# A change to a kernel

A Trainium2 kernel in raw Bass. Each change is traced through the code before it is run; then its result is given, and at the end why.

## The inputs

The reference program's inputs, by name, type and shape:

~~~text
x: float32 [50000, 128]
src: int32 [25000]
dst: int32 [25000]
edge_attr_10: float32 [25000, 10]
edge_weight: float32 [25000]
L0_gnn_W1_l: float32 [128, 128]
L0_gnn_b1_l: float32 [128]
L0_gnn_W1_r: float32 [128, 128]
L0_gnn_W2_l: float32 [128, 128]
L0_gnn_b2_l: float32 [128]
L0_gnn_W2_r: float32 [128, 128]
L1_gnn_Wq: float32 [128, 128]
L1_gnn_bq: float32 [128]
L1_gnn_Wk: float32 [128, 128]
L1_gnn_bk: float32 [128]
L1_gnn_Wv: float32 [128, 128]
L1_gnn_bv: float32 [128]
L1_gnn_We: float32 [10, 128]
L1_gnn_Wskip: float32 [128, 128]
L1_gnn_bskip: float32 [128]
L1_gnn_Wbeta: float32 [384, 1]
L1_gnn_gn_w: float32 [128]
L1_gnn_gn_b: float32 [128]
L1_gnn_gn_ms: float32 [128]
L1_gnn_W1: float32 [128, 512]
L1_gnn_b1: float32 [512]
L1_gnn_W2: float32 [512, 128]
L1_gnn_b2: float32 [128]
L2_gnn_W0: float32 [128, 256]
L2_gnn_b0: float32 [256]
L2_gnn_W1: float32 [256, 256]
L2_gnn_b1: float32 [256]
L2_gnn_Wl: float32 [256, 128]
L2_gnn_bl: float32 [128]
L2_gnn_g0: float32 [256]
L2_gnn_be0: float32 [256]
L2_gnn_g1: float32 [256]
L2_gnn_be1: float32 [256]
L3_gnn_W: float32 [128, 128]
L3_gnn_b: float32 [128]
~~~

## The kernel

This version passes the check below. Parts that the changes do not touch are left out, as marked.

~~~python
import concourse.bass as bass
from concourse import mybir
from contextlib import ExitStack
F32 = mybir.dt.float32
BF16 = mybir.dt.bfloat16
I32 = mybir.dt.int32
ALU = mybir.AluOpType
ACT = mybir.ActivationFunctionType
AX = mybir.AxisListType
P = 128
D = 128
N_NODES, N_EDGES = 50000, 25000
NB = 4
TILE = NB * P
TILES = -(-N_NODES // TILE)
NODES = TILES * TILE
LAST = N_NODES - (TILES - 1) * TILE
EB = -(-N_EDGES // P)
EDGES = EB * P
EROWS = EDGES + P
GB = 7
BATCHES = EB // GB
EBATCH = 4
ETILE = EBATCH * P
ETILES = EB // EBATCH
# ... lines 26 to 28 left out
HEADS, HC = 8, 16
HID = 256
FF = 512
BIG = 3.0e38
EPS = 1e-5
BROW = {"b1l": (0, 128), "b2l": (128, 128), "skip": (256, 129), "ffn2": (388, 128),
# ... lines 35 to 41 left out
def ds(a, n):
    return bass.ds(a, n)
# ... lines 44 to 47 left out
class Chain:
    def __init__(self, eng, sem, per):
        self.eng, self.sem, self.per = eng, sem, per
    def begin(self, step):
        self.base, self.n = step * self.per, 0
    def resume(self, step, n):
        self.base, self.n = step * self.per, n
    def link(self, ins):
        self.n += 1
        assert self.n <= self.per
        ins.then_inc(self.sem, 1)
        self.eng.wait_ge(self.sem, self.base + self.n)
    def mark(self, ins):
        self.n += 1
        assert self.n <= self.per
        ins.then_inc(self.sem, 1)
# ... lines 64 to 69 left out
def setup_phase(nc, C, A):
    ctx = ExitStack()
    with ctx:
        def sb(name, shape, dt=F32):
            return ctx.enter_context(nc.sbuf_tensor("p0_" + name, shape, dt))
        def sem(name):
            C.sems.append(ctx.enter_context(nc.semaphore("p0_" + name)))
            return C.sems[-1]
        dst_i = sb("dst_i", [P, EB], I32)
        tau_i = sb("tau_i", [P, EB], I32)
        blk_i = sb("blk_i", [P, EB], I32)
        tau_f = sb("tau_f", [P, EB])
        blk_f = sb("blk_f", [P, EB])
        oh_t = sb("oh_t", [P, 28, TILES], BF16)
        oh_b = sb("oh_b", [P, EB, NB], BF16)
# ... lines 85 to 92 stand in the diff
        ceil_j = sb("ceil_j", [TILES, NB], I32)
        rt = sb("rt", [TILES, 2])
        upper = sb("upper", [TILES, TILES])
        quant = sb("quant", [TILES, 7])
        endc = sb("endc", [TILES, 1])
# ... lines 98 to 121 left out
        wskT = sb("wskT", [P, D])
        gbc = sb("gbc", [P, 2, HID])
        tmpk = sb("tmpk", [P, STEPS])
        pcnt = ctx.enter_context(nc.psum_tensor("p0_pcnt", [TILES, NB], F32))
# ... lines 126 to 142 left out
        split_in = sem("split_in")
        block = ctx.enter_context(nc.Block())
        GRP = 28
        NG = EB // GRP
        @block.sync
# ... lines 148 to 158 stand in the diff
                (C.wg0[:, :], A.gW0), (C.wg1[:, :, :], A.gW1.rearrange("(c p) o -> p c o", p=P)),
                (C.wgl[:, :, :], A.gWl.rearrange("(c p) o -> p c o", p=P)),
# ... lines 161 to 167 stand in the diff
                sp.dma_start(brow[:, at:at + D], src).then_inc(loaded_c, 16)
            for n, src in enumerate((A.gb0, A.gb1, A.gbe0, A.gbe1)):
                sp.dma_start(brow2[:, n, :], src).then_inc(loaded_c, 16)
            sp.dma_start(gbc[:, 0, :], A.gg0.partition_broadcast(P)[:, 0, :]).then_inc(loaded_c, 16)
            sp.dma_start(gbc[:, 1, :], A.gg1.partition_broadcast(P)[:, 0, :]).then_inc(loaded_c, 16)
            sp.dma_start(wbc[:, 0, :], A.wbeta_a.partition_broadcast(P)[:, 0, :]).then_inc(loaded_c, 16)
            sp.dma_start(wbc[:, 1, :], A.wbeta_c.partition_broadcast(P)[:, 0, :]).then_inc(loaded_c, 16)
            sp.dma_start(wcols[:, 0:1], A.wbeta_b_col).then_inc(loaded_c, 16)
            sp.dma_start(wcols[:, 1:2], A.wbeta_c_col).then_inc(loaded_c, 16)
            sp.dma_start(bskc[:, :], A.bskip_col).then_inc(loaded_c, 16)
            sp.wait_ge(made, 7)
            for m, w in ((C.msg, D), (C.msga, D + HEADS), (C.msg2, HID)):
                sp.dma_start(m[EDGES:EROWS, :], zrow[:, 0:w]).then_inc(zeroed, 16)
            sp.dma_start(C.msgx[EDGES:EROWS, :], minus1[:, :]).then_inc(zeroed, 16)
# ... lines 182 to 189 left out
            sp.wait_ge(loaded_w, 16 * C.n_w)
            sp.wait_ge(zeroed, 64)
        @block.gpsimd
        def _(pool):
            nc.gpsimd.iota(iota_i[:, :], pattern=[[1, TILE]], base=0, channel_multiplier=0).then_inc(made, 1)
            nc.gpsimd.iota(pidx_i[:, :], pattern=[[0, 1]], base=0, channel_multiplier=1).then_inc(made, 1)
            nc.gpsimd.memset(C.ident[:, :], 0.0).then_inc(made, 1)
            nc.gpsimd.memset(onesf[:, :], 1.0).then_inc(made, 1)
            nc.gpsimd.memset(zrow[:, :], 0.0).then_inc(made, 1)
            nc.gpsimd.memset(minus1[:, :], -1.0).then_inc(made, 1)
            nc.gpsimd.memset(C.gate[:, :], 1.0).then_inc(made, 1)
            pool.wait_ge(made, 7)
            pool.affine_select(out=C.ident[:, :], in_=C.ident[:, :], compare_op=ALU.not_equal, fill=1.0,
                               base=0, pattern=[[-1, P]], channel_multiplier=1).then_inc(made, 1)
            nc.gpsimd.memset(C.ones3[:, :], 1.0).then_inc(made, 1)
            nc.gpsimd.memset(C.ext[:, :, 0:1], 1.0).then_inc(made, 1)
        @block.vector
        def _(dve):
# ... lines 208 to 250 left out
            dve.sem_inc(sel_ready, 1)
            dve.wait_ge(pe_made, 2)
            L(V.tensor_copy(quant_sb[:, :], psel[:, :]))
            dve.sem_inc(quant_ready, 1)
# ... lines 255 to 284 left out
            dve.wait_ge(loaded_w, 16 * C.n_w)
            inv = float((1.0 + EPS) ** -0.5)
            for n, name in enumerate(("gcn0", "gcn1")):
                at = BROW[name][0]
                b2 = brow[:, at:at + HID]
                L(V.scalar_tensor_tensor(b2, gbc[0:1, n, :], inv, brow2[:, n, :], ALU.mult, ALU.mult))
                L(V.tensor_tensor(b2, b2, brow2[:, 2 + n, :], ALU.add))
            L(V.scalar_tensor_tensor(C.wg0[:, :], gbc[:, 0, :], inv, C.wg0[:, :], ALU.mult, ALU.mult))
            for c in range(2):
                L(V.scalar_tensor_tensor(C.wg1[:, c, :], gbc[:, 1, :], inv, C.wg1[:, c, :], ALU.mult, ALU.mult))
# ... lines 295 to 303 stand in the diff
            L(V.tensor_copy(C.wsk[:, D:D + 1], pu[:, 0:1]))
            L(V.tensor_copy(brow[:, 256 + D:257 + D], pu[0:1, 1:2]))
            L(V.memset(brow[:, 385:388], 0.0))
            for n in range(3):
                L(V.tensor_copy(bsplit[:, n, :], brow[:, :]))
                L(V.tensor_tensor(brow[:, :], brow[:, :], bsplit[:, n, :], ALU.subtract))
            dve.sem_inc(split_ready, 1)
        @block.tensor
        def _(pe):
            pe.wait_ge(block_oh, 1)
            for g in range(NG):
                pe.wait_ge(oh_made, g + 1)
                for j in range(GRP):
                    e = g * GRP + j
                    mm = nc.tensor.matmul(pcnt[:, :], oh_t[:, j, :], oh_b[:, e, :], start=(e == 0), stop=(e == EB - 1))
                mm.then_inc(oh_used, 1)
# ... lines 320 to 329 left out
KINDS = {
# ... lines 331 to 338 left out
def conv_phase(nc, C, kind, gather_from, msgs, node_from, result):
    cfg = KINDS[kind]
    F, W, AW, widths = cfg["F"], cfg["W"], cfg["AW"], cfg["tiles"]
# ... lines 342 to 350 left out
    ctx = ExitStack()
    with ctx:
        def sb(name, shape, dt=F32):
            return ctx.enter_context(nc.sbuf_tensor(f"{kind}_{name}", shape, dt))
        def ps(name, shape):
            return ctx.enter_context(nc.psum_tensor(f"{kind}_{name}", shape, F32))
        def sem(name):
            C.sems.append(ctx.enter_context(nc.semaphore(f"{kind}_{name}")))
            return C.sems[-1]
        gbuf = sb("gbuf", [P, 2, GB, W if F else 1])
        idx = sb("idx", [P, 2, GB], I32)
# ... lines 362 to 379 left out
        prod = sb("prod", [P, U, NB, D]) if kind == "attn" else None
# ... lines 381 to 390 left out
        paced, stores_paced = sem("paced"), sem("stores_paced")
        idx_ready = sem("idx_ready")
        gathered = C.gathered.get(kind)
        rows_in = C.rows_in.get(kind)
# ... lines 395 to 397 left out
        gated = [sem(f"gated{c}") for c in range(4)]
# ... lines 399 to 413 left out
        block = ctx.enter_context(nc.Block())
        def trips(eng):
            return eng.value_load(C.trips[0:1, 0:1], min_val=TILES // U, max_val=(STEPS - 4) // U)
        def step_loop(eng, body, after=None):
# ... lines 418 to 479 left out
                def body(i, k):
                    s = U * i + k
                    if not (isinstance(i, int) and i == 0):
                        pool.wait_ge(post_chain, LP * (s - 2))
                    pool.wait_ge(acc_chain, LA * (s + 1))
                    nc.gpsimd.tensor_tensor(prod[:, k, :, :], feat[:, k, :, :],
                                            C.wo_bc[:, :].unsqueeze(1).to_broadcast([P, NB, D]), ALU.mult)\
                        .then_inc(helper, 1)
                    pool.wait_ge(tile_in[k], 16 * (i + 1))
                    nc.gpsimd.tensor_tensor(y[:, k, :, :], feat[:, k, :, :], tile0[:, k, :, :], ALU.add)\
                        .then_inc(helper, 1)
# ... lines 491 to 529 left out
        def _(dve):
            V = nc.vector
            a, p = Chain(dve, acc_chain, LA), Chain(dve, post_chain, LP)
            def make_onehot(i, k):
# ... lines 534 to 548 left out
                ins = V.tensor_tensor(oh, iota, tab.unsqueeze(2).to_broadcast([P, NB, P]), ALU.is_equal)
                if gcn:
# ... lines 551 to 553 left out
                    ins = V.tensor_tensor(oh, oh, wt.unsqueeze(2).to_broadcast([P, NB, P]), ALU.mult)
# ... lines 555 to 619 left out
            def finish_post(i, k):
# ... lines 621 to 624 left out
                elif kind == "gcn3":
# ... lines 626 to 631 left out
                    for b in range(NB):
                        ins = V.scalar_tensor_tensor(y[:, k, b, :], u[:, b, :], small[:, k, 7, b:b + 1],
# ... lines 634 to 637 left out
                else:
# ... lines 639 to 642 left out
                    for b in range(NB):
                        ins = V.scalar_tensor_tensor(hrow[:, k, b, :], xd[:, k, b, :], small[:, k, 2, b:b + 1],
# ... lines 645 to 659 left out
            def body(i, k):
                make_onehot(*ahead(i, k, 2))
                accumulate(*ahead(i, k, 1))
                if norm and not (isinstance(i, int) and i == k == 0):
                    finish_post(*ahead(i - 1, k, U - 1))
                if LP:
                    post(i, k)
                if kind == "attn":
                    finish_post(i, k)
                if kind == "attn" and not (isinstance(i, int) and i == k == 0):
                    graph_stats(*ahead(i - 1, k, U - 1))
# ... lines 671 to 792 left out
        def _(act):
# ... lines 794 to 866 left out
            def store(i, k):
                s = U * i + k
                node = load_row(act, s, 4, 1, (TILES - 1) * TILE)[0]
                pi, pk = ahead(i - 1, k, U - 1)
# ... lines 871 to 874 left out
                if kind == "attn":
                    act.sem_inc(stores_paced, 1)
# ... lines 877 to 882 left out
            def body(i, k):
# ... lines 884 to 887 left out
                stored = not (isinstance(i, int) and i == 0 and k < 2)
# ... lines 889 to 918 left out
            def after(n, m):
                finish(m, U - 1)
                store(m, U - 2)
                store(m, U - 1)
                for k in range(U):
# ... lines 924 to 938 stand in the diff
            return ctx.enter_context(nc.sbuf_tensor("es_" + name, shape, dt))
        def ps(name, shape):
            return ctx.enter_context(nc.psum_tensor("es_" + name, shape, F32))
# ... lines 942 to 1065 stand in the diff
            V.tensor_scalar(C.dinv[:, :], C.deg[:, :], 1.0, 0.0, ALU.add, ALU.is_gt)
            V.tensor_scalar(dg[:, 0, :], C.deg[:, :], 1.0, 1e-30, ALU.add, ALU.max).then_inc(deg_chain, 2)
            dve.wait_ge(deg_root, 1)
# ... lines 1069 to 1192 stand in the diff
    with ctx:
        def sb(name, shape, dt=F32):
            return ctx.enter_context(nc.sbuf_tensor("ff_" + name, shape, dt))
        def ps(name, shape):
            return ctx.enter_context(nc.psum_tensor("ff_" + name, shape, F32))
        def sem(name):
            C.sems.append(ctx.enter_context(nc.semaphore("ff_" + name)))
            return C.sems[-1]
        hl = sb("hl", [P, LAST])
        hT = sb("hT", [P, 2, TILE])
        x1 = sb("x1", [P, 2, NB, D])
# ... lines 1204 to 1215 left out
        py = ps("py", [P, NB, D])
# ... lines 1217 to 1224 left out
        block = ctx.enter_context(nc.Block())
# ... lines 1226 to 1235 left out
        def _(sp):
            sp.dma_start(hl[:, :], C.hT[:, (TILES - 1) * TILE:N_NODES]).then_inc(hl_in, 16)
            def load_h(i, q):
                sp.dma_start(hT[:, q, :], C.hT[:, ds((2 * i + q) * TILE, TILE)]).then_inc(hT_in[q], 16)
            def load_x(i, q):
                sp.dma_start(x1[:, q, :, :], rows_tile(C.x1, 2 * i + q)).then_inc(x1_in[q], 16)
# ... lines 1242 to 1244 left out
            def body(i, q, new, first, last):
                t = 2 * i + q
                final = isinstance(i, int) and i == TILES // 2 - 1
                if not final:
                    sp.wait_ge(hn_ready, t + 1)
                    load_h(i + 1, q)
                    sp.wait_ge(chain_s, LP * t + 1)
                    load_x(i + 1, q)
                sp.wait_ge(x2_ready, t + 1)
                sp.dma_start(rows_tile(C.x2, t), x2[:, q, :, :]).then_inc(x2_out[q], 16)
                sp.wait_ge(x2s_ready, t + 1)
                sp.dma_start(rows_tile(C.x2s, t), x2s[:, q, :, :]).then_inc(x2_out[q], 16)
# ... lines 1257 to 1260 left out
        def _(pe):
            T = nc.tensor
# ... lines 1263 to 1270 left out
            def down(i, q, first):
# ... lines 1272 to 1275 left out
                for b in range(NB):
# ... lines 1277 to 1280 left out
                    for c in range(FC):
                        mm = T.matmul(py[:, b, :], g[:, q, c, nodes], C.wf2[:, c, :], start=False, stop=(c == FC - 1))
                mm.then_inc(y_ps, 1)
            up(0, 0, True)
            def body(i, q, new, first, last):
                if not last:
                    up(i + (q + 1) // 2, (q + 1) % 2, False)
                down(i, q, first)
            tiles(pe, body)
        @block.scalar
        def _(act):
# ... lines 1292 to 1301 left out
            def rows(i, q, new):
# ... lines 1303 to 1307 left out
                for b in range(NB):
                    ins = S.activation(x2[:, q, b, :], y[:, q, b, :], ACT.Identity,
                                       bias=small[:, q, 3, b:b + 1], scale=small[:, q, 2, b:b + 1])
                ins.then_inc(x2_ready, 1)
            gelu(0, 0, True)
            def body(i, q, new, first, last):
                if not last:
                    gelu(i + (q + 1) // 2, (q + 1) % 2, new and q == 0)
                rows(i, q, new)
            tiles(act, body)
        @block.vector
        def _(dve):
# ... lines 1320 to 1363 left out
        def _(pool):
# ... lines 1365 to 1374 left out
            def body(i, q, new, first, last):
                t = 2 * i + q
                pool.wait_ge(chain_s, LP * t + 5)
                if not new:
                    pool.wait_ge(x2_ready, t - 1)
                nc.gpsimd.tensor_tensor(small[:, q, 2, :], small[:, q, 0, :], half_pow[:, :], ALU.pow)\
                    .then_inc(root_s, 1)
                scaled(i, q, new)
            tiles(pool, body)
def clear_semaphores(nc, sems):
    nums = sorted(s.num for s in sems)
    with nc.Block() as block:
        @block.sync
        def _(sp):
            at = 0
            for n in range(1, len(nums) + 1):
                if n == len(nums) or nums[n] != nums[n - 1] + 1:
                    sp.sem_clear(range(nums[at], nums[n - 1] + 1))
                    at = n
def build(nc, A, out):
    ctx = ExitStack()
    C = Names()
# ... lines 1397 to 1411 stand in the diff
        C.ext = keep("ext", [P, EB, 3])
        C.keep, C.base = keep("keep", [P, STEPS]), keep("base", [P, STEPS])
        C.meta, C.trips = keep("meta", [1, META * STEPS], I32), keep("trips", [1, 2], I32)
        C.dst_tab, C.w_tab = keep("dst_tab", [P, NB * STEPS]), keep("w_tab", [P, NB * STEPS])
        C.inv_cnt, C.deg, C.dinv = (keep(n, [P, NB * TILES]) for n in ("inv_cnt", "deg", "dinv"))
        C.gstats = keep("gstats", [P, 6 * TILES])
        def scratch(name, shape):
            return nc.dram_tensor("scratch_" + name, shape, F32, kind="Internal").ap()
        C.bounce = scratch("bounce", (7, STEPS))
        C.msgx, C.msg = scratch("msgx", (EROWS, 131)), scratch("msg", (EROWS, D))
        C.msga, C.msg2 = scratch("msga", (EROWS, D + HEADS)), scratch("msg2", (EROWS, HID))
# ... lines 1423 to 1436 stand in the diff
            lambda: conv_phase(nc, C, "gcn2", C.g1s, C.msg2, (C.g1s,), C.z),
            lambda: conv_phase(nc, C, "gcn3", C.z, C.msg, (C.z, C.x2), C.x3),
            lambda: conv_phase(nc, C, "pool", C.x3, C.msg, (C.x3,), out),
        ]
# ... lines 1441 to 1447 stand in the diff
            clear_semaphores(nc, C.sems)
def layout(inputs):
    import numpy as np
    g = {k: np.asarray(v) for k, v in inputs.items()}
# ... lines 1452 to 1457 stand in the diff
        "x": np.concatenate([g["x"], np.zeros((NODES - N_NODES, D), np.float32)]),
# ... lines 1459 to 1471 stand in the diff
        "wbeta_b_col": g["L1_gnn_Wbeta"][D:2 * D], "wbeta_c_col": g["L1_gnn_Wbeta"][2 * D:3 * D],
        "gn_w": g["L1_gnn_gn_w"][:, None], "gn_b": g["L1_gnn_gn_b"][:, None], "gn_ms": g["L1_gnn_gn_ms"][:, None],
        "fW1": g["L1_gnn_W1"], "fb1": g["L1_gnn_b1"].reshape(FF // P, P).T, "fW2": g["L1_gnn_W2"],
        "fb2": g["L1_gnn_b2"][None],
# ... lines 1476 to 1482 left out
def kernel(**inputs):
# ... lines 1484 to 1488 left out
    A = Names(**{
# ... lines 1490 to 1495 left out
~~~

## The check

Each version is built for the chip and then run in the instruction-level simulator with its race detector on. The run must end, and the outputs must be finite and agree with the reference within bounds. A version can fail by a data race, a semaphore race, a deadlock, NaN or inf, wrong values, a read of memory that it has not written, or a refusal by the build. The simulator fills memory that was never written with NaN and refuses most reads of bytes that still belong to an earlier tile. The race detector takes semaphore waits and drains, with what follows from them, as order. Queue order serves between TensorE's matmuls and transposes, except in the row-tile case below; on another engine it does not order a compute instruction's write after an earlier compute instruction's read, whatever the distance. It also counts as data races, when nothing orders them, two engines on one PSUM bank and 32-partition quadrant, reads included; two matmuls from different row tiles of one tiling mode into one bank and quadrant; and two Pool instructions in which different Q7 cores both read or both write the same 16 partitions, the cores being counted from each operand's start partition. A wait on an engine's compute instruction covers its earlier compute instructions. Most reads of SBUF or PSUM bytes last written under another tensor's name are refused, padding included.

## Change 1, to the kernel above

~~~diff
--- before.py
+++ after.py
@@ -85,8 +85,6 @@
         iota_i = sb("iota_i", [P, TILE], I32)
         pidx_i = sb("pidx_i", [P, 1], I32)
         pidx = sb("pidx", [P, 1])
-        head_i = sb("head_i", [P, 1], I32)
-        head_f = sb("head_f", [P, 1])
         cnt = sb("cnt", [TILES, NB])
         ceil_f = sb("ceil_f", [TILES, NB])
         ceil_i = sb("ceil_i", [TILES, NB], I32)
@@ -148,11 +146,9 @@
         def _(sp):
             sp.dma_start(dst_i[:, :], A.dst_cols).then_inc(loaded_dst, 16)
             for dst, src in (
-                (C.src_sb[:, :], A.src_cols), (C.dst_sb[:, :], A.dst_cols),
+                (C.src_sb[:, :], A.src_cols),
                 (C.w1l[:, :], A.W1lT), (C.w1r[:, :], A.W1rT), (C.w2l[:, :], A.W2lT), (C.w2r[:, :], A.W2rT),
-                (C.wq[:, :], A.Wq), (C.wk[:, :], A.Wk), (C.wv[:, :], A.Wv),
-                (C.wek[0:10, :], A.We), (C.wek[10:11, :], A.bk), (C.wev[0:10, :], A.We), (C.wev[10:11, :], A.bv),
-                (C.bq[:, :], A.bq), (C.wsk[:, 0:D], A.Wskip), (wskT[:, :], A.WskipT),
+                (C.wq[:, :], A.Wq), (C.wsk[:, 0:D], A.Wskip), (wskT[:, :], A.WskipT),
                 (C.gnw[:, :], A.gn_w), (C.gnb[:, :], A.gn_b), (C.gnms[:, :], A.gn_ms),
                 (C.wf1[:, :], A.fW1), (C.bf1[:, :], A.fb1),
                 (C.wf2[:, :, :], A.fW2.rearrange("(c p) o -> p c o", p=P)),
@@ -161,7 +157,7 @@
                 (C.wp[:, :], A.pW), (C.bl_bc[:, :], A.gbl.partition_broadcast(P)[:, 0, :]),
             ):
                 sp.dma_start(dst, src).then_inc(loaded_w, 16)
-            C.n_w = 27
+            C.n_w = 19
             sp.dma_start(w_sb[:, :], A.w_cols).then_inc(loaded_c, 16)
             for name, src in (("b1l", A.b1l), ("b2l", A.b2l), ("skip", A.bskip), ("ffn2", A.fb2), ("pool", A.pb)):
                 at = BROW[name][0]
@@ -295,9 +291,6 @@
             L(V.tensor_tensor(C.wo_bc[:, :], wbc[:, 0, :], wbc[:, 1, :], ALU.add))
             L(V.tensor_tensor(dcol[:, :], wcols[:, 0:1], wcols[:, 1:2], ALU.subtract))
             dve.sem_inc(dcol_ready, 1)
-            L(V.tensor_scalar(head_i[:, :], pidx_i[:, :], 4, None, ALU.logical_shift_right))
-            L(V.tensor_copy(head_f[:, :], head_i[:, :]))
-            L(V.tensor_scalar(C.headw[:, :], C.iota[:, 0:HEADS], head_f[:, :], float(HC) ** -0.5, ALU.is_equal, ALU.mult))
             L(V.tensor_copy(C.ext[:, :, 1], w_sb[:, :]))
             L(V.tensor_copy(C.ext[:, :, 2], dst_i[:, :]))
             dve.wait_ge(pe_made, 3)
@@ -924,15 +917,12 @@
                     act.wait_ge(out_in[k], 16 * n)
                     act.sem_inc(stores_paced, 1)
             step_loop(act, body, after)
-def batches(eng, body):
-    for q in range(2):
-        body(0, q, True, q == 0)
-    with eng.Fori(1, ETILES // 2) as i:
-        for q in range(2):
-            body(i, q, False, False)
-    body(ETILES // 2, 0, False, False)
-def edge_scores_phase(nc, C, A):
-    B, W = EBATCH, ETILE
+def edge_phase(nc, C, A):
+    JT = 4
+    NT = EB // JT
+    JM = 7
+    NM = EB // JM
+    GR, MR = 3, 3
     ctx = ExitStack()
     with ctx:
         def sb(name, shape, dt=F32):
@@ -942,124 +932,157 @@
         def sem(name):
             C.sems.append(ctx.enter_context(nc.semaphore("es_" + name)))
             return C.sems[-1]
-        idx = sb("idx", [P, 2, 2, B], I32)
-        gx = sb("gx", [P, 2, 2, B, D])
-        gT = sb("gT", [P, 2, B, P])
-        ea = sb("ea", [11, 2, W])
-        dT = sb("dT", [HEADS, 2, W + 2], I32)
-        q_sb = sb("q_sb", [P, W])
-        prod = sb("prod", [P, W])
-        v_sb = sb("v_sb", [P, 2, B, D])
-        al = sb("al", [HEADS, 2, W])
-        cut = sb("cut", [HEADS, 2, W])
-        fm = sb("fm", [HEADS, 2, W])
-        dg = sb("dg", [P, 2, NB * TILES])
-        pX = [ps("pX0", [P, B, P]), ps("pX1", [P, B, P])]
-        pq, pk, pv, pa = ps("pq", [P, W]), ps("pk", [P, W]), ps("pv", [P, B, D]), ps("pa", [HEADS, W])
-        gated = [sem("gated0"), sem("gated1")]
-        ones_made, idx_ready = sem("ones_made"), sem("idx_ready")
-        gathered = C.gathered["scores"]
-        rows_in = [sem("rows_in0"), sem("rows_in1")]
-        stored = [sem("stored0"), sem("stored1")]
-        x_ps, xT_ready = sem("x_ps"), sem("xT_ready")
-        kq_ps, v_ps = sem("kq_ps"), sem("v_ps")
-        q_ready, prod_ready = sem("q_ready"), sem("prod_ready")
-        a_ps, a_ready = sem("a_ps"), sem("a_ready")
-        v_ready = sem("v_ready")
-        cut_made, fm_ready = sem("cut_made"), sem("fm_ready")
+        src, dst = sb("src", [P, EB], I32), sb("dst", [P, EB], I32)
+        near = sb("near", [P, 2, EB], I32)
+        bq_bc = sb("bq_bc", [P, D])
+        wkv, wekv = sb("wkv", [P, 2 * D]), sb("wekv", [11, 2 * D])
+        gx = sb("gx", [P, GR, 2, JT, D])
+        xT = sb("xT", [P, 2, 2, JT, P])
+        ea = sb("ea", [11, 2, JT * P])
+        q_sb = sb("q_sb", [P, JT, D])
+        prod = sb("prod", [P, JT, D])
+        v = sb("v", [P, EB, D])
+        al = sb("al", [P, HEADS, EB])
+        fm = sb("fm", [P, HEADS, EB])
+        mx = sb("mx", [P, HEADS, EB])
+        cut = sb("cut", [P, 2, EB])
+        cut_all = sb("cut_all", [P, HEADS, EB])
+        through = sb("through", [P, 2, HEADS])
+        throughT = sb("throughT", [HEADS, 2, P])
+        spare = q_sb[:, :, :].rearrange("p j d -> p (j d)")
+        first = spare[:, 0:HEADS]
+        run = spare[0:HEADS, HEADS:HEADS + P + 1]
+        MW = JM * (D + HEADS)
+        assert MR * MW <= GR * 2 * JT * D and 2 * NB * TILES <= HEADS * EB
+        msg = gx[:, :, :, :, :].rearrange("p k c j f -> p (k c j f)")[:, 0:MR * MW]\
+            .rearrange("p (k j f) -> p k j f", k=MR, j=JM)
+        dg = mx[:, :, :].rearrange("p h j -> p (h j)")[:, 0:2 * NB * TILES].rearrange("p (c n) -> p c n", c=2)
+        pX = [ps("pxs", [P, JT, P]), ps("pxd", [P, JT, P])]
+        pkv = [ps("pkv_" + "ab"[q], [P, JT, 2 * D]) for q in range(2)]
+        pq = [ps("pq_" + "ab"[q], [P, JT, D]) for q in range(2)]
+        loaded, ones_made = sem("loaded"), sem("ones_made")
+        gathered = [sem(f"gathered{k}") for k in range(GR)]
+        ea_in = [sem("ea_in0"), sem("ea_in1")]
+        x_ps, xT_ready, kv_ps, q_ps = sem("x_ps"), sem("xT_ready"), sem("kv_ps"), sem("q_ps")
+        q_ready, prod_ready, alpha_ready, v_ready = sem("q_ready"), sem("prod_ready"), sem("alpha_ready"), sem("v_ready")
         deg_chain, deg_root = sem("deg_chain"), sem("deg_root")
+        cut_chain, cut_ps = sem("cut_chain"), sem("cut_ps")
+        max_chain, turned, dif_ready, ex_ready = sem("max_chain"), sem("turned"), sem("dif_ready"), sem("ex_ready")
+        msg_ready, den_ready = sem("msg_ready"), sem("den_ready")
+        stored = [sem(f"stored{k}") for k in range(MR)]
         block = ctx.enter_context(nc.Block())
+        N_LOAD = 9
+        @block.sync
+        def _(sp):
+            for to, of in (
+                (src[:, :], A.src_pm), (dst[:, :], A.dst_pm),
+                (near[:, 0, :], A.dst_prev_pm), (near[:, 1, :], A.dst_next_pm),
+                (bq_bc[:, :], A.bq_row.partition_broadcast(P)[:, 0, :]),
+                (wkv[:, 0:D], A.Wk), (wkv[:, D:2 * D], A.Wv),
+                (wekv[:, 0:D], A.Wek), (wekv[:, D:2 * D], A.Wev),
+            ):
+                sp.dma_start(to, of).then_inc(loaded, 16)
+            sp.wait_ge(ones_made, 1)
+            for n in range(NT):
+                if n >= 2:
+                    sp.wait_ge(kv_ps, n - 1)
+                sp.dma_start(ea[0:10, n % 2, :], A.ea_pm[:, n * JT * P:(n + 1) * JT * P]).then_inc(ea_in[n % 2], 16)
+            rows = C.msga[0:EDGES, :].rearrange("(p j) f -> p j f", j=EB)
+            for m in range(NM):
+                sp.wait_ge(msg_ready, m + 1)
+                sp.wait_ge(den_ready, m + 1)
+                sp.dma_start(rows[:, m * JM:(m + 1) * JM, :], msg[:, m % MR, :, :]).then_inc(stored[m % MR], 16)
+            for k in range(MR):
+                sp.wait_ge(stored[k], 16 * ((NM - 1 - k) // MR + 1))
         @block.gpsimd
         def _(pool):
             nc.gpsimd.memset(ea[:, :, :], 1.0).then_inc(ones_made, 1)
-            def body(i, q, new, first):
-                n = 2 * i + q
-                if not new:
-                    pool.wait_ge(x_ps, 2 * (n - 1))
-                nc.gpsimd.tensor_copy(idx[:, q, 0, :], C.src_sb[:, ds(n * B, B)]).then_inc(idx_ready, 1)
-                nc.gpsimd.tensor_copy(idx[:, q, 1, :], C.dst_sb[:, ds(n * B, B)]).then_inc(idx_ready, 1)
-                pool.wait_ge(idx_ready, 2 * n + 2)
-                if not new:
-                    pool.wait_ge(gated[q], i)
-                nc.gpsimd.tensor_tensor(C.gate_out[:, q:q + 1], C.gate[:, :], C.gate[:, :], ALU.mult)\
-                    .then_inc(gated[q], 1)
-                for c in range(2):
-                    for j in range(B):
+            pool.wait_ge(loaded, 16 * N_LOAD)
+            for n in range(NT):
+                if n >= GR:
+                    pool.wait_ge(x_ps, 2 * (n - GR + 1))
+                for c, idx in ((0, src), (1, dst)):
+                    for j in range(JT):
+                        at = n * JT + j
                         pool.indirect_dma_start(
-                            out=gx[:, q, c, j, :], out_offset=None, in_=C.x1[:, :],
-                            in_offset=bass.IndirectOffsetOnAxis(ap=idx[:, q, c, j:j + 1], axis=0))\
-                            .then_inc(gathered[q], 16)
-            batches(pool, body)
-        @block.sync
-        def _(sp):
-            sp.wait_ge(ones_made, 1)
-            def body(i, q, new, first):
-                n = 2 * i + q
-                if not new:
-                    sp.wait_ge(v_ps, n - 1)
-                    sp.wait_ge(fm_ready, n - 1)
-                sp.dma_start(ea[0:10, q, :], A.ea_rows[:, ds(n * W, W)]).then_inc(rows_in[q], 16)
-                sp.dma_start(dT[:, q, :], A.dst_row[:, ds(n * W, W + 2)].partition_broadcast(HEADS)[:, 0, :])\
-                    .then_inc(rows_in[q], 16)
-            batches(sp, body)
+                            out=gx[:, n % GR, c, j, :], out_offset=None, in_=C.x1[:, :],
+                            in_offset=bass.IndirectOffsetOnAxis(ap=idx[:, at:at + 1], axis=0))\
+                            .then_inc(gathered[n % GR], 16)
         @block.tensor
         def _(pe):
             T = nc.tensor
-            def body(i, q, new, first):
-                n = 2 * i + q
-                pe.wait_ge(gathered[q], 16 * 2 * B * (i + 1))
+            for c in range(2):
+                pe.wait_ge(cut_chain, 7)
+                T.transpose(pX[c][0:HEADS, 0, :], through[:, c, :], C.ident[:, :]).then_inc(cut_ps, 1)
+            def turn(n):
+                pe.wait_ge(gathered[n % GR], 16 * 2 * JT * (n // GR + 1))
                 for c in range(2):
-                    if not first:
-                        pe.wait_ge(xT_ready, 2 * n - 1 + c)
-                    for j in range(B):
-                        mm = T.transpose(pX[c][:, j, :], gx[:, q, c, j, :], C.ident[:, :])
+                    if n == 0:
+                        pe.wait_ge(cut_chain, 9)
+                    else:
+                        pe.wait_ge(xT_ready, 2 * (n - 1) + c + 1)
+                    for j in range(JT):
+                        mm = T.transpose(pX[c][:, j, :], gx[:, n % GR, c, j, :], C.ident[:, :])
                     mm.then_inc(x_ps, 1)
-                pe.wait_ge(rows_in[q], 32 * (i + 1))
+            def products(n):
+                q = n % 2
+                pe.wait_ge(ea_in[q], 16 * (n // 2 + 1))
+                pe.wait_ge(xT_ready, 2 * n + 1)
+                if n == 0:
+                    pe.wait_ge(loaded, 16 * N_LOAD)
+                if n >= 2:
+                    pe.wait_ge(v_ready, n - 1)
+                    pe.wait_ge(prod_ready, n - 1)
+                for j in range(JT):
+                    T.matmul(pkv[q][:, j, :], xT[:, q, 0, j, :], wkv[:, :], start=True, stop=False)
+                    mm = T.matmul(pkv[q][:, j, :], ea[:, q, j * P:(j + 1) * P], wekv[:, :], start=False, stop=True)
+                mm.then_inc(kv_ps, 1)
                 pe.wait_ge(xT_ready, 2 * n + 2)
-                if not first:
-                    pe.wait_ge(prod_ready, n)
-                T.matmul(pq[:, :], C.wq[:, :], gT[:, 1, :, :], start=True, stop=True)
-                T.matmul(pk[:, :], C.wk[:, :], gT[:, 0, :, :], start=True, stop=False)
-                T.matmul(pk[:, :], C.wek[:, :], ea[:, q, :], start=False, stop=True).then_inc(kq_ps, 1)
-                if not first:
-                    pe.wait_ge(v_ready, n)
-                for j in range(B):
-                    T.matmul(pv[:, j, :], gT[:, 0, j, :], C.wv[:, :], start=True, stop=False)
-                    mm = T.matmul(pv[:, j, :], ea[:, q, j * P:(j + 1) * P], C.wev[:, :], start=False, stop=True)
-                mm.then_inc(v_ps, 1)
-                pe.wait_ge(prod_ready, n + 1)
-                if not first:
-                    pe.wait_ge(a_ready, n)
-                T.matmul(pa[:, :], C.headw[:, :], prod[:, :], start=True, stop=True).then_inc(a_ps, 1)
-            batches(pe, body)
+                if n >= 2:
+                    pe.wait_ge(q_ready, n - 1)
+                for j in range(JT):
+                    mm = T.matmul(pq[q][:, j, :], xT[:, q, 1, j, :], C.wq[:, :], start=True, stop=True)
+                mm.then_inc(q_ps, 1)
+            turn(0)
+            for n in range(NT):
+                if n + 1 < NT:
+                    turn(n + 1)
+                products(n)
+            pe.wait_ge(max_chain, 2)
+            T.transpose(pX[0][0:HEADS, 0, :], fm[:, :, EB - 1], C.ident[:, :]).then_inc(turned, 1)
+            pe.wait_ge(max_chain, 4)
+            T.transpose(pX[1][:, 0, 0:HEADS], run[:, 0:P], C.ident[0:HEADS, 0:HEADS]).then_inc(turned, 1)
+            pe.wait_ge(max_chain, 10)
+            T.transpose(pX[0][0:HEADS, 0, :], mx[:, :, 0], C.ident[:, :]).then_inc(turned, 1)
+            pe.wait_ge(max_chain, 12)
+            T.transpose(pX[1][:, 0, 0:HEADS], run[:, 1:P + 1], C.ident[0:HEADS, 0:HEADS]).then_inc(turned, 1)
         @block.scalar
         def _(act):
             S = nc.scalar
             act.wait_ge(deg_chain, 2)
             S.activation(dg[:, 1, :], dg[:, 0, :], ACT.Sqrt).then_inc(deg_root, 1)
-            def body(i, q, new, first):
-                n = 2 * i + q
+            def read_x(n):
                 for c in range(2):
-                    act.wait_ge(x_ps, 2 * n + 1 + c)
-                    S.activation(gT[:, c, :, :], pX[c][:, :, :], ACT.Copy).then_inc(xT_ready, 1)
-                act.wait_ge(kq_ps, n + 1)
-                S.activation(q_sb[:, :], pq[:, :], ACT.Identity, bias=C.bq[:, :]).then_inc(q_ready, 1)
-                act.wait_ge(v_ps, n + 1)
-                if not new:
-                    act.wait_ge(stored[q], 48 * i)
-                S.activation(v_sb[:, q, :, :], pv[:, :, :], ACT.Copy).then_inc(v_ready, 1)
-                act.wait_ge(a_ps, n + 1)
-                S.activation(al[:, q, :], pa[:, :], ACT.Copy).then_inc(a_ready, 1)
-                act.wait_ge(v_ready, n + 1)
-                act.dma_start(C.v_e[ds(n * W, W), :].rearrange("(b p) f -> p b f", p=P), v_sb[:, q, :, :])\
-                    .then_inc(stored[q], 16)
-                act.wait_ge(a_ready, n + 1)
-                act.dma_start(C.alphaT[:, ds(n * W, W)], al[:, q, :]).then_inc(stored[q], 16)
-                act.wait_ge(fm_ready, n + 1)
-                act.dma_start(C.fmaxT[:, ds(n * W, W)], fm[:, q, :]).then_inc(stored[q], 16)
-            batches(act, body)
-            act.wait_ge(stored[0], 48 * (ETILES // 2 + 1))
-            act.wait_ge(stored[1], 48 * (ETILES // 2))
+                    act.wait_ge(x_ps, 2 * n + c + 1)
+                    if n >= 2:
+                        act.wait_ge(q_ps if c else kv_ps, n - 1)
+                    S.activation(xT[:, n % 2, c, :, :], pX[c][:, :, :], ACT.Copy).then_inc(xT_ready, 1)
+            def read_v(n):
+                act.wait_ge(kv_ps, n + 1)
+                S.activation(v[:, n * JT:(n + 1) * JT, :], pkv[n % 2][:, :, D:2 * D], ACT.Copy).then_inc(v_ready, 1)
+            read_x(0)
+            for n in range(NT):
+                if n + 1 < NT:
+                    read_x(n + 1)
+                read_v(n)
+            act.wait_ge(dif_ready, 1)
+            S.activation(fm[:, :, :], al[:, :, :], ACT.Exp, scale=float(HC) ** -0.5).then_inc(ex_ready, 1)
+            act.wait_ge(ex_ready, 1)
+            for m in range(NM):
+                if m >= MR:
+                    act.wait_ge(stored[m % MR], 16 * (m // MR))
+                S.activation(msg[:, m % MR, :, D:D + HEADS],
+                             fm[:, :, m * JM:(m + 1) * JM].rearrange("p h j -> p j h"), ACT.Copy).then_inc(den_ready, 1)
         @block.vector
         def _(dve):
             V = nc.vector
@@ -1069,124 +1092,79 @@
             V.reciprocal(dg[:, 1, :], dg[:, 1, :]).then_inc(deg_chain, 1)
             dve.wait_ge(deg_chain, 3)
             V.tensor_tensor(C.dinv[:, :], C.dinv[:, :], dg[:, 1, :], ALU.mult)
-            def body(i, q, new, first):
-                n = 2 * i + q
-                dve.wait_ge(rows_in[q], 32 * (i + 1))
-                V.tensor_tensor(cut[:, q, :], dT[:, q, 1:W + 1], dT[:, q, 0:W], ALU.not_equal).then_inc(cut_made, 1)
-                dve.wait_ge(cut_made, 2 * n + 1)
-                V.tensor_scalar(cut[:, q, :], cut[:, q, :], -BIG, None, ALU.mult).then_inc(cut_made, 1)
+            c = Chain(dve, cut_chain, 9)
+            c.begin(0)
+            dve.wait_ge(loaded, 16 * N_LOAD)
+            c.link(V.tensor_tensor(cut[:, :, :], near[:, :, :], dst[:, :].unsqueeze(1).to_broadcast([P, 2, EB]),
+                                   ALU.not_equal))
+            c.link(V.tensor_scalar(cut[:, :, :], cut[:, :, :], -BIG, None, ALU.mult))
+            for s in range(2):
+                V.tensor_reduce(through[:, s, 0:1], cut[:, s, :], AX.X, ALU.min).then_inc(cut_chain, 1)
+            c.n += 2
+            dve.wait_ge(cut_chain, 4)
+            c.link(V.tensor_copy(cut_all[:, :, :], cut[:, 0, :].unsqueeze(1).to_broadcast([P, HEADS, EB])))
+            c.link(V.memset(cut_all[:, :, 0:1], -BIG))
+            c.link(V.tensor_copy(through[:, :, 1:HEADS], through[:, :, 0:1].to_broadcast([P, 2, HEADS - 1])))
+            for s in range(2):
+                dve.wait_ge(cut_ps, s + 1)
+                c.mark(V.tensor_copy(throughT[:, s, :], pX[s][0:HEADS, 0, :]))
+            dve.wait_ge(cut_chain, 9)
+            for n in range(NT):
+                q = n % 2
+                dve.wait_ge(q_ps, n + 1)
+                if n:
+                    dve.wait_ge(prod_ready, n)
+                V.tensor_tensor(q_sb[:, :, :], pq[q][:, :, :],
+                                bq_bc[:, :].unsqueeze(1).to_broadcast([P, JT, D]), ALU.add).then_inc(q_ready, 1)
                 dve.wait_ge(q_ready, n + 1)
-                V.tensor_tensor(prod[:, :], pk[:, :], q_sb[:, :], ALU.mult).then_inc(prod_ready, 1)
-                dve.wait_ge(a_ready, n + 1)
-                dve.wait_ge(cut_made, 2 * n + 2)
-                if not first:
-                    dve.wait_ge(fm_ready, n)
-                if not new:
-                    dve.wait_ge(stored[q], 48 * i)
-                V.tensor_tensor_scan(fm[:, q, :], cut[:, q, :], al[:, q, :],
-                                     -BIG if first else fm[:, 1 - q, W - 1:W], ALU.add, ALU.max).then_inc(fm_ready, 1)
-            batches(dve, body)
-def edge_softmax_phase(nc, C, A):
-    B, W = EBATCH, ETILE
-    ctx = ExitStack()
-    with ctx:
-        def sb(name, shape, dt=F32):
-            return ctx.enter_context(nc.sbuf_tensor("ex_" + name, shape, dt))
-        def sem(name):
-            C.sems.append(ctx.enter_context(nc.semaphore("ex_" + name)))
-            return C.sems[-1]
-        dT = sb("dT", [HEADS, 2, W + 2], I32)
-        al = sb("al", [HEADS, 2, W])
-        fm = sb("fm", [HEADS, 2, W])
-        v_sb = sb("v_sb", [P, 2, B, D])
-        cut = sb("cut", [HEADS, 2, W])
-        mx = sb("mx", [HEADS, 2, W])
-        dif = sb("dif", [HEADS, 2, W])
-        ex = sb("ex", [HEADS, 2, W])
-        msg = sb("msg", [P, 2, B, D + HEADS])
-        pe_x = ctx.enter_context(nc.psum_tensor("ex_pe", [P, B, HEADS], F32))
-        rows_in = [sem("rows_in0"), sem("rows_in1")]
-        stored = [sem("stored0"), sem("stored1")]
-        cut_made, mx_ready, dif_ready, ex_ready = sem("cut_made"), sem("mx_ready"), sem("dif_ready"), sem("ex_ready")
-        exT_ps, msg_ready = sem("exT_ps"), sem("msg_ready")
-        paced = sem("paced")
-        block = ctx.enter_context(nc.Block())
-        @block.sync
-        def _(sp):
-            def load(i, q):
-                n = 2 * i + q
-                at = (ETILES - 1 - n) * W
-                sp.dma_start(dT[:, q, :], A.dst_row[:, ds(at, W + 2)].partition_broadcast(HEADS)[:, 0, :])\
-                    .then_inc(rows_in[q], 16)
-                sp.dma_start(al[:, q, :], C.alphaT[:, ds(at, W)]).then_inc(rows_in[q], 16)
-                sp.dma_start(fm[:, q, :], C.fmaxT[:, ds(at, W)]).then_inc(rows_in[q], 16)
-                sp.dma_start(v_sb[:, q, :, :], C.v_e[ds(at, W), :].rearrange("(b p) f -> p b f", p=P))\
-                    .then_inc(rows_in[q], 16)
-            def store(i, q):
-                n = 2 * i + q
-                at = (ETILES - 1 - n) * W
-                sp.wait_ge(msg_ready, n + 1)
-                sp.sem_inc(paced, 1)
-                sp.dma_start(C.msga[ds(at, W), :].rearrange("(b p) f -> p b f", p=P), msg[:, q, :, :])\
-                    .then_inc(stored[q], 16)
-            half = ETILES // 2
-            load(0, 0)
-            load(0, 1)
-            with sp.Fori(0, half - 1) as i:
-                store(i, 0)
-                load(i + 1, 0)
-                store(i, 1)
-                load(i + 1, 1)
-            store(half - 1, 0)
-            load(half, 0)
-            store(half - 1, 1)
-            store(half, 0)
-            sp.wait_ge(stored[0], 16 * (half + 1))
-            sp.wait_ge(stored[1], 16 * half)
-        @block.vector
-        def _(dve):
-            V = nc.vector
-            def body(i, q, new, first):
-                n = 2 * i + q
-                dve.wait_ge(rows_in[q], 64 * (i + 1))
-                V.tensor_tensor(cut[:, q, :], dT[:, q, 1:W + 1], dT[:, q, 2:W + 2], ALU.not_equal).then_inc(cut_made, 1)
-                dve.wait_ge(cut_made, 2 * n + 1)
-                V.tensor_scalar(cut[:, q, :], cut[:, q, :], -BIG, None, ALU.mult).then_inc(cut_made, 1)
-                dve.wait_ge(cut_made, 2 * n + 2)
-                if not first:
-                    dve.wait_ge(mx_ready, n)
-                V.tensor_tensor_scan(mx[:, q, ::-1], cut[:, q, ::-1], fm[:, q, ::-1],
-                                     -BIG if first else mx[:, 1 - q, 0:1], ALU.add, ALU.max).then_inc(mx_ready, 1)
-                dve.wait_ge(mx_ready, n + 1)
-                V.tensor_tensor(dif[:, q, :], al[:, q, :], mx[:, q, :], ALU.subtract).then_inc(dif_ready, 1)
-                dve.wait_ge(exT_ps, n + 1)
-                if not new:
-                    dve.wait_ge(stored[q], 16 * i)
-                V.tensor_copy(msg[:, q, :, D:D + HEADS], pe_x[:, :, :])
-                V.tensor_tensor(msg[:, q, :, 0:D].rearrange("p b (h c) -> p b h c", c=HC),
-                                v_sb[:, q, :, :].rearrange("p b (h c) -> p b h c", c=HC),
-                                pe_x[:, :, :].unsqueeze(3).to_broadcast([P, B, HEADS, HC]), ALU.mult)\
-                    .then_inc(msg_ready, 1)
-            batches(dve, body)
-        @block.scalar
-        def _(act):
-            def body(i, q, new, first):
-                n = 2 * i + q
-                act.wait_ge(dif_ready, n + 1)
-                nc.scalar.activation(ex[:, q, :], dif[:, q, :], ACT.Exp).then_inc(ex_ready, 1)
-            batches(act, body)
-        @block.tensor
-        def _(pe):
-            def body(i, q, new, first):
-                n = 2 * i + q
-                pe.wait_ge(ex_ready, n + 1)
-                if not first:
-                    pe.wait_ge(msg_ready, n)
-                for j in range(B):
-                    mm = nc.tensor.matmul(pe_x[:, j, :], ex[:, q, j * P:(j + 1) * P], C.ident[0:HEADS, 0:HEADS],
-                                          start=True, stop=True)
-                mm.then_inc(exT_ps, 1)
-            batches(pe, body)
+                if n:
+                    dve.wait_ge(alpha_ready, n)
+                V.tensor_tensor(prod[:, :, :], pkv[q][:, :, 0:D], q_sb[:, :, :], ALU.mult).then_inc(prod_ready, 1)
+                dve.wait_ge(prod_ready, n + 1)
+                V.tensor_reduce(al[:, :, n * JT:(n + 1) * JT].rearrange("p h j -> p j h"),
+                                prod[:, :, :].rearrange("p j (h c) -> p j h c", c=HC), AX.X, ALU.add)\
+                    .then_inc(alpha_ready, 1)
+            def flat(t):
+                return t.rearrange("p h j -> p (h j)")
+            m = Chain(dve, max_chain, 99)
+            m.begin(0)
+            dve.wait_ge(alpha_ready, NT)
+            m.link(V.tensor_copy(first[:, :], al[:, :, 0]))
+            m.link(V.tensor_tensor_scan(flat(fm[:, :, :]), flat(cut_all[:, :, :]), flat(al[:, :, :]),
+                                        -BIG, ALU.add, ALU.max))
+            m.link(V.memset(run[:, 0:1], -BIG))
+            dve.wait_ge(turned, 1)
+            m.link(V.tensor_tensor_scan(run[:, 1:P + 1], throughT[:, 0, :], pX[0][0:HEADS, 0, :], -BIG, ALU.add, ALU.max))
+            dve.wait_ge(turned, 2)
+            m.link(V.scalar_tensor_tensor(al[:, :, 0], pX[1][:, 0, 0:HEADS], cut[:, 0, 0:1], first[:, :], ALU.add, ALU.max))
+            m.link(V.tensor_tensor_scan(flat(fm[:, :, :]), flat(cut_all[:, :, :]), flat(al[:, :, :]),
+                                        -BIG, ALU.add, ALU.max))
+            m.link(V.tensor_copy(al[:, :, 0], first[:, :]))
+            m.link(V.tensor_copy(cut_all[:, :, :], cut[:, 1, :].unsqueeze(1).to_broadcast([P, HEADS, EB])))
+            m.link(V.memset(cut_all[:, :, EB - 1:EB], -BIG))
+            m.link(V.tensor_tensor_scan(flat(mx[:, :, :])[:, ::-1], flat(cut_all[:, :, :])[:, ::-1],
+                                        flat(fm[:, :, :])[:, ::-1], -BIG, ALU.add, ALU.max))
+            m.link(V.memset(run[:, P:P + 1], -BIG))
+            dve.wait_ge(turned, 3)
+            m.link(V.tensor_tensor_scan(run[:, 0:P][:, ::-1], throughT[:, 1, :][:, ::-1], pX[0][0:HEADS, 0, :][:, ::-1],
+                                        -BIG, ALU.add, ALU.max))
+            dve.wait_ge(turned, 4)
+            m.link(V.tensor_copy(first[:, :], fm[:, :, EB - 1]))
+            m.link(V.scalar_tensor_tensor(fm[:, :, EB - 1], pX[1][:, 0, 0:HEADS], cut[:, 1, EB - 1:EB], first[:, :],
+                                          ALU.add, ALU.max))
+            m.link(V.tensor_tensor_scan(flat(mx[:, :, :])[:, ::-1], flat(cut_all[:, :, :])[:, ::-1],
+                                        flat(fm[:, :, :])[:, ::-1], -BIG, ALU.add, ALU.max))
+            V.tensor_tensor(al[:, :, :], al[:, :, :], mx[:, :, :], ALU.subtract).then_inc(dif_ready, 1)
+            dve.wait_ge(ex_ready, 1)
+            dve.wait_ge(v_ready, NT)
+            for m in range(NM):
+                if m >= MR:
+                    dve.wait_ge(stored[m % MR], 16 * (m // MR))
+                part = slice(m * JM, (m + 1) * JM)
+                V.tensor_tensor(msg[:, m % MR, :, 0:D].rearrange("p j (h c) -> p j h c", c=HC),
+                                v[:, part, :].rearrange("p j (h c) -> p j h c", c=HC),
+                                fm[:, :, part].rearrange("p h j -> p j h").unsqueeze(3).to_broadcast([P, JM, HEADS, HC]),
+                                ALU.mult).then_inc(msg_ready, 1)
 def ffn_phase(nc, C, A):
     ctx = ExitStack()
     FC = FF // P
@@ -1397,15 +1375,13 @@
     with ctx:
         def keep(name, shape, dt=F32):
             return ctx.enter_context(nc.sbuf_tensor("c_" + name, shape, dt))
-        C.src_sb, C.dst_sb = keep("src", [P, EB], I32), keep("dst", [P, EB], I32)
-        for name in ("w1l", "w1r", "w2l", "w2r", "wq", "wk", "wv", "wp", "wo_bc", "bl_bc", "ident"):
+        C.src_sb = keep("src", [P, EB], I32)
+        for name in ("w1l", "w1r", "w2l", "w2r", "wq", "wp", "wo_bc", "bl_bc", "ident"):
             C[name] = keep(name, [P, D])
-        C.wek, C.wev = keep("wek", [11, D]), keep("wev", [11, D])
         C.wsk = keep("wsk", [P, D + 1])
-        C.bq, C.gnw, C.gnb, C.gnms = (keep(n, [P, 1]) for n in ("bq", "gnw", "gnb", "gnms"))
+        C.gnw, C.gnb, C.gnms = (keep(n, [P, 1]) for n in ("gnw", "gnb", "gnms"))
         C.wf1, C.bf1, C.wf2 = keep("wf1", [P, FF]), keep("bf1", [P, FF // P]), keep("wf2", [P, FF // P, D])
         C.wg0, C.wg1, C.wgl = keep("wg0", [P, HID]), keep("wg1", [P, 2, HID]), keep("wgl", [P, 2, D])
-        C.headw = keep("headw", [P, HEADS])
         C.iota = keep("iota", [P, TILE])
         C.gate, C.gate_out = keep("gate", [P, 1]), keep("gate_out", [P, 4])
         C.ones3, C.bias3 = keep("ones3", [3, P], BF16), keep("bias3", [3, BROWS], BF16)
@@ -1423,14 +1399,11 @@
         C.h, C.x1, C.x2, C.x2s, C.z, C.x3 = (scratch(n, (NODES, D)) for n in ("h", "x1", "x2", "x2s", "z", "x3"))
         C.g1s = scratch("g1s", (NODES, HID))
         C.hT = scratch("hT", (D, NODES))
-        C.v_e = scratch("v_e", (EDGES, D))
-        C.alphaT, C.fmaxT = scratch("alphaT", (HEADS, EDGES)), scratch("fmaxT", (HEADS, EDGES))
         stages = [
             lambda: setup_phase(nc, C, A),
             lambda: conv_phase(nc, C, "sage1", A.x, C.msgx, (A.x,), C.h),
             lambda: conv_phase(nc, C, "sage2", C.h, C.msg, (C.h, A.x), C.x1),
-            lambda: edge_scores_phase(nc, C, A),
-            lambda: edge_softmax_phase(nc, C, A),
+            lambda: edge_phase(nc, C, A),
             lambda: conv_phase(nc, C, "attn", None, C.msga, (C.x1,), C.hT),
             lambda: ffn_phase(nc, C, A),
             lambda: conv_phase(nc, C, "gcn1", C.x2s, C.msg, (C.x2s,), C.g1s),
@@ -1441,7 +1414,7 @@
         for name in ("gathered", "rows_in"):
             C[name] = {
                 kind: [ctx.enter_context(nc.semaphore(f"{kind}_{name}{q}")) for q in range(2)]
-                for kind in (*(k for k in KINDS if KINDS[k]["F"]), "scores")}
+                for kind in KINDS if KINDS[kind]["F"]}
         for stage in stages:
             C.sems = []
             stage()
@@ -1452,6 +1425,8 @@
     def cols(v, fill):
         v = np.concatenate([v, np.full(EDGES - N_EDGES, fill, v.dtype)])
         return np.ascontiguousarray(v.reshape(EB, P).T)
+    def pad(v, fill):
+        return np.concatenate([v, np.full(EDGES - N_EDGES, fill, v.dtype)])
     pad_node = NODES - 1
     no_node = np.full(1, -1, g["dst"].dtype)
     a = {
@@ -1459,13 +1434,18 @@
         "src_cols": cols(g["src"], 0),
         "dst_cols": cols(g["dst"], pad_node),
         "w_cols": cols(g["edge_weight"], 0),
-        "dst_row": np.concatenate([no_node, g["dst"], np.full(EDGES - N_EDGES, pad_node, g["dst"].dtype), no_node])[None],
-        "ea_rows": np.concatenate([g["edge_attr_10"].T, np.zeros((10, EDGES - N_EDGES), np.float32)], axis=1),
+        "src_pm": pad(g["src"], 0).reshape(P, EB),
+        "dst_pm": pad(g["dst"], pad_node).reshape(P, EB),
+        "dst_prev_pm": np.concatenate([no_node, pad(g["dst"], pad_node)[:-1]]).reshape(P, EB),
+        "dst_next_pm": np.concatenate([pad(g["dst"], pad_node)[1:], no_node]).reshape(P, EB),
+        "ea_pm": np.concatenate([g["edge_attr_10"].T, np.zeros((10, EDGES - N_EDGES), np.float32)], axis=1)
+        .reshape(10, P, EB).transpose(0, 2, 1).reshape(10, EDGES),
         "W1lT": g["L0_gnn_W1_l"].T, "W1rT": g["L0_gnn_W1_r"].T,
         "W2lT": g["L0_gnn_W2_l"].T, "W2rT": g["L0_gnn_W2_r"].T,
         "b1l": g["L0_gnn_b1_l"][None], "b2l": g["L0_gnn_b2_l"][None],
-        "Wq": g["L1_gnn_Wq"], "Wk": g["L1_gnn_Wk"], "Wv": g["L1_gnn_Wv"], "We": g["L1_gnn_We"],
-        "bq": g["L1_gnn_bq"][:, None], "bk": g["L1_gnn_bk"][None], "bv": g["L1_gnn_bv"][None],
+        "Wq": g["L1_gnn_Wq"], "Wk": g["L1_gnn_Wk"], "Wv": g["L1_gnn_Wv"], "bq_row": g["L1_gnn_bq"][None],
+        "Wek": np.concatenate([g["L1_gnn_We"], g["L1_gnn_bk"][None]]),
+        "Wev": np.concatenate([g["L1_gnn_We"], g["L1_gnn_bv"][None]]),
         "Wskip": g["L1_gnn_Wskip"], "WskipT": g["L1_gnn_Wskip"].T,
         "bskip": g["L1_gnn_bskip"][None], "bskip_col": g["L1_gnn_bskip"][:, None],
         "wbeta_a": g["L1_gnn_Wbeta"][0:D, 0][None], "wbeta_c": g["L1_gnn_Wbeta"][2 * D:3 * D, 0][None],
~~~

### Trace

1. The diff in order.
 - Setup: drops `head_i`, `head_f` and three head-weight links, eight weight loads, and sets `C.n_w = 19`.
 - `batches`, `edge_scores_phase` and `edge_softmax_phase` go; `edge_phase` comes, unrolled, NT = 196/4 = 49 tiles, NM = 196/7 = 28 chunks.
 - New SBUF: `src`, `dst`, `near`, `bq_bc`, `wkv`, `wekv`, three-slot `gx`, two-slot `xT` and `ea`, `q_sb`, `prod`, `v`, `al`, `fm`, `mx`, `cut`, `cut_all`, `through`, `throughT`; views `first`/`run` on `q_sb`, `msg` on `gx`, `dg` on `mx`.
 - New PSUM: `pX` two tensors, `pkv` two, `pq` two. New semaphores for loads, gathers, products, maxima and stores.
 - SP loads and stores; Pool gathers; PE turns and multiplies; ACT copies, Exp and denominators; DVE cuts, logits, scans and messages.
 - `build`: keeps and scratch removed, stage list shortened. `layout`: partition-major edge arrays and concatenated bias rows.

2. Load count. The old tuple held 27 entries. Removed: `C.dst_sb`, `C.wk`, `C.wv`, two `C.wek`, two `C.wev`, `C.bq`, which is 8. 27 − 8 = 19, matching `C.n_w = 19`. The new phase issues 2 + 2 + 1 + 2 + 2 = 9 loads, matching `N_LOAD = 9`. Whether an omitted line still names a removed keep cannot be seen.

3. Space. The phase's SBUF, per partition: index arrays 3136, `bq_bc` 512, `wkv` and `wekv` 2048, `gx` 12288, `xT` 8192, `ea` 4096, `q_sb` and `prod` 4096, `v` 100352, four `[P, 8, 196]` arrays 25088, `cut` 1568, `through` pair 1088: 162464 bytes. The Trainium skill's SBUF page gives about 208 KiB usable, so some 50 KB is left for the keeps; those printed with known sizes are well below that, though `STEPS` is not printed. PSUM: `pX` 1 + 1 banks, `pkv` [128, 4, 256] fp32 = 4096 bytes, 2 banks each, `pq` 1 each: 2 + 4 + 2 = 8 banks, all of them.

4. Cut chain. Links 1 and 2, two reductions to 4, links 5, 6, 7, marks 8 and 9; `per` is 9. PE waits `cut_chain` 7 before reading `through`, whose last write is link 7. DVE reads `pX[s]` after `cut_ps` s + 1, and `turn(0)` holds with `pe.wait_ge(cut_chain, 9)`. Both banks are free by then.

5. Do gathers overwrite unread rows? At n = 3 Pool waits `x_ps` 2; tile 0's second transpose group makes it 2. At n = 48 it waits 94, and tile 45 makes 2·46 = 92 … the formula is checked in the next step.

6. Correction: `2 * (n - GR + 1)` at n = 48 is 2·46 = 92, equal to tile 45's final count; and at n = 3 it is 2. The PE wait `16 * 2 * JT * (n // GR + 1)` is 128 for tile 0, and the next gathers on that semaphore cannot start before tile 0's transposes, so no later increment fills the count.

7. Is `ea` loaded too soon? At n = 2 SP waits `kv_ps` 1, set by the last `pkv` matmul of tile 0; at n = 48 it waits 47, tile 46. Row 10 holds Pool's ones, ordered by `sp.wait_ge(ones_made, 1)` and then `ea_in`. Column j·128 + p of `ea_pm` is edge 196p + j, the one `src[p, j]` indexes, so the operands agree.

8. `xT` reuse: `read_x(2)` waits `kv_ps` 1 for c = 0 and `q_ps` 1 for c = 1, which are the last readers of tile 0's halves. `pX[c]` rewrite waits `xT_ready` 2(n−1)+c+1, ACT's copy of the previous tile. Each closes.

9. `pkv` against PE. `products(2)` waits `v_ready` 1 and `prod_ready` 1, so both readers of tile 0 have finished before slot 0 is rewritten. Each j writes 1 KiB, two j per bank, each group ended before the next opens.

10. `pkv` readers against each other. ACT runs `act.wait_ge(kv_ps, n + 1)` and reads `pkv[n % 2][:, :, D:2 * D]` over all four j. DVE reads `pkv[q][:, :, 0:D]` in the `prod` multiply. For j = 0 the K half is bytes 0–511 and the V half 512–1023 of one bank; j = 1 fills the rest of it; j = 2, 3 fill the second bank. Both engines therefore read both banks, on all four quadrants. Does anything order them?

11. Tile 0: ACT does `read_x(0)`, `read_x(1)`, then waits `kv_ps` 1 and reads V. DVE waits `q_ps` 1, adds the bias, waits its own `q_ready` 1 and reads K. ACT's waits before this read name only PE's `x_ps` and `kv_ps` (and the early `deg_chain`). DVE's in its tile loop name `q_ps`, `q_ready`, `alpha_ready`, `prod_ready`; it first waits for `v_ready` at `dve.wait_ge(v_ready, NT)`, after the loop. `q_ps` comes later on PE than `kv_ps`, but that does not say ACT's copy has ended.

12. Could PE carry the order? Before q products PE waits `xT_ready` 2n + 2, which ACT increments in `read_x(n)`, before `read_v(n)` in its stream; so it proves nothing about `read_v(n)`. PE's waits on `v_ready` and `prod_ready` are for n − 1 at tile n, so they cover readers up to tile n−2, not tile n's. At n = 24 the result is the same: slot 0, ACT after `kv_ps` 25, DVE after `q_ps` 25, no link. At n = 48 it is also the same. The Trainium skill's PSUM page says that ACT and DVE reading one bank and quadrant collide, even on disjoint columns and even for reads. The check counts that. In the old phase `pk` and `pv` were separate tensors in separate banks, so this pairing is new.

13. Remaining: the maxima. `max_chain` links: 2 local scan, 4 `run`, 10 reverse scan, 12 reverse `run`, 15 final; PE waits 2, 4, 10, 12 and DVE waits `turned` 1 to 4 before each PSUM read. Every max takes a finite operand, so −BIG + −BIG = −inf does not survive. `first` and `run` overlay `q_sb` after `alpha_ready` 49, behind its last reader.

14. Overlays: `dg` uses 784 of 1568 floats of `mx`; the later linked waits cover the `C.dinv` read. `msg` needs 3·952 = 2856 of 3072 floats of `gx`; ACT and DVE write it after `dif_ready`/`ex_ready`, behind all transposes. The store waits both `msg_ready` and `den_ready`, and rewriting waits `stored[m % MR]` 16·(m // 3). Nothing breaks here.

15. Weighing: one fault stands. ACT's V copy and DVE's K multiply read the same `pkv` banks with no wait between them, from tile 0 on, on every tile. The lack of order holds on every schedule, although actual overlap depends on timing. No build refusal or earlier unordered access shows in the printed lines. The forecast is a PSUM bank race reported in the edge phase.

Verdict before the run: it fails with a data race (chance of passing: 5 in 100).

### Result

The version failed with a data race.

~~~text
PsumBankConflict: PSUM bank conflict (core 0): DVE READ(es_pkv_a) and the earlier Activation READ(es_pkv_a) both use PSUM bank 2, partitions 0-31, and nothing orders them: the earlier instruction is Activation instruction #1196 and engine DVE is only synchronized with Activation instructions through #1193.
Prior Instruction I-8874 : ACT Activation wait:S[es_kv_ps]>=1 out=[dt.float32@es_v_set:[[25088, 128], [1, 512]]] in=[dt.float32@es_pkv_a_set+128:[[1024, 128], [256, 4], [1, 128]], 0, 1, 0] func=ActivationFunctionType.Copy  update:S[es_v_ready]++1
Current Instruction I-9339 : DVE TensorTensor wait:S[es_q_ready]>=1 out=[dt.float32@es_prod_set:[[512, 128], [1, 512]]] in=[dt.float32@es_pkv_a_set:[[1024, 128], [256, 4], [1, 128]], dt.float32@es_q_sb_set:[[512, 128], [1, 512]]] op=AluOpType.mult  update:S[es_prod_ready]++1
~~~

## Trying a fix

Steps 10 to 12 already found this fault. Activation #1196 reads `es_pkv_a_set+128`, the V half, DVE reads its K half, and DVE knows Activation only through #1193. A repair must place DVE's K read behind the same tile's `v_ready` increment; the multiply itself is the one place needed.

~~~diff
--- before.py
+++ after.py
@@ -1120,4 +1120,5 @@
                 if n:
                     dve.wait_ge(alpha_ready, n)
+                dve.wait_ge(v_ready, n + 1)
                 V.tensor_tensor(prod[:, :, :], pkv[q][:, :, 0:D], q_sb[:, :, :], ALU.mult).then_inc(prod_ready, 1)
                 dve.wait_ge(prod_ready, n + 1)
~~~

For tile n, `v_ready` reaches n + 1 only when ACT's V copy has ended, so both banks are free of ACT before DVE reads K. ACT's tile loop waits on PE alone, and PE's `products(n)` asks for `v_ready`, `prod_ready` and `q_ready` only at n - 1, so no cycle closes. Slot reuse still waits for both readers. The remaining risk is a second fault in the maxima or messages, or a value error, that the early stop hid. Chance of passing: 88 in 100.

The patched version stopped with an error in the simulator.

~~~text
RuntimeError: Attempt to update semaphore #220 gcn2_h2T_ready but it's being used by a software dma
~~~

### A second try, on top of the first

The run got past the edge phase, so the first fault is gone; another one that it hid now shows. Semaphore #220, in "gcn2" the compute semaphore `gcn2_h2T_ready`, still counts as used by a software DMA. In `edge_phase`, `gathered = [sem(f"gathered{k}") for k in range(GR)]` takes three semaphores from the phase's own context, and Pool's indirect DMAs increment them. Their numbers are freed at the phase's end, and "gcn2" likely got one of them; clearing the count does not remove that use. The old phase took `C.gathered["scores"]`, held by `build` for the whole kernel; the change replaced this and dropped `"scores"` from the dictionary. A repair can hold three such semaphores in `build`. `ea_in`, `loaded` and `stored` are raised by SP's DMAs and may stay local.

~~~diff
--- before.py
+++ after.py
@@ -962,5 +962,5 @@
         pq = [ps("pq_" + "ab"[q], [P, JT, D]) for q in range(2)]
         loaded, ones_made = sem("loaded"), sem("ones_made")
-        gathered = [sem(f"gathered{k}") for k in range(GR)]
+        gathered = C.gathered["scores"]
         ea_in = [sem("ea_in0"), sem("ea_in1")]
         x_ps, xT_ready, kv_ps, q_ps = sem("x_ps"), sem("xT_ready"), sem("kv_ps"), sem("q_ps")
@@ -1417,4 +1417,5 @@
                 kind: [ctx.enter_context(nc.semaphore(f"{kind}_{name}{q}")) for q in range(2)]
                 for kind in KINDS if KINDS[kind]["F"]}
+        C.gathered["scores"] = [ctx.enter_context(nc.semaphore(f"scores_gathered{k}")) for k in range(3)]
         for stage in stages:
             C.sems = []
~~~

The three gather semaphores now live in `build`'s context and stand outside `C.sems`, so no later phase gets their numbers. They start at 0 and serve one phase, so every wait keeps its count. The passing kernel held four semaphores under `"scores"`, two in each dictionary; three fit where those did. The list's length 3 matches `GR`. What may remain is a fault after the stop in "gcn2", or wrong values in the softmax. Chance of passing: 91 in 100.

The patched version passed the check.

The passing run confirms both repairs together. The second also rests on the run before it, which failed without it. That #220 was one of the three gather numbers was inferred, since no message prints their numbers; the run that passed after only their owner changed bears it out. The second try makes the program keep the simulator's rule. By the end of the edge phase the gathers had landed, and `clear_semaphores` zeroed the counts before later phases, so no run shows that a chip would have met that fault.

The new wait gives up the overlap of the two reads. It also holds DVE's multiply behind ACT's `read_x(n + 1)`, which stands before `read_v(n)` on ACT. The first try's "A repair must place" is too strong: K and V in separate PSUM tensors, with the 256-column products split, would fit the same four banks and need no order between the readers. That form was not run. The patched version was not run on a chip.

## Why change 1 failed

The rule, on the PSUM page that step 12 names, is that two engines on one bank and quadrant conflict, reads included. Before the change `pk` and `pv` stood in separate tensors, so in separate banks, and needed no order between their readers.

A chip would be exposed too: that page measured ScalarE reads against VectorE reads, in overlapping streams, raising `PSUM_COLLISION` on 20 of 20 executes, disjoint columns included, with mostly wrong data. Overlap in this kernel was not run on a chip.

The second fault has another rule: the simulator refuses a compute update of a semaphore that still counts as used by a software DMA, and `sem_clear` alone does not remove that use. The Trainium skill's DMA page likewise says to dedicate a semaphore to DMA. Before the change `build` made the gather semaphores once and held them to the end of the kernel, outside `C.sems`, so a later phase could not take their numbers.

The trace in hindsight. The forecast was right, by the real cause of the first stop. Steps 10 to 12 decided it and hold.

The weighing in step 15, "one fault stands", is incomplete. Step 1 lists the new semaphores for gathers and step 6 checks their counts, but no step asks who owns them after the phase ends or why `build` had held the old ones. That second fault showed only once the first was mended.

Step 5 is false in "At n = 48 it waits 94": 2·(48 − 3 + 1) = 92, as step 6 corrected.

Step 3 leaves the keeps' total open because `STEPS` is not printed, and step 2 leaves possible uses of removed keeps in left-out lines open. The failing version got through the build and into this phase, which settles both doubts. Steps 13 and 14, apart from the early use of `dg`, lie after the first stop; their code stands unchanged in the patched version, which passed.

To carry over. When two matmul outputs that had their own PSUM tensors are merged into one, list which engines read each bank: ACT and DVE reading different columns of one bank and quadrant still need an order between them, by a wait or by what follows from waits. When a phase stops using a semaphore held for the whole kernel, ask why it was held: one raised by Pool's DMAs must not return, with only a `sem_clear`, to a pool from which later phases draw semaphores for compute instructions.
